# A change to a kernel

A Trainium2 kernel in Tile for eight cores. Each change is traced through the code before it is run; then its result is given, and at the end why.

## The inputs

From the reference program:

~~~python
kernel_name = 'mk_adaln_d1_jaxref_r4_478657'
~~~

The reference program's inputs, by name, type and shape, before any split over the cores:

~~~text
L0_attn_x: bfloat16 [8, 1024, 256]
L0_attn_W_in: bfloat16 [256, 512]
L0_attn_b_in: bfloat16 [512]
L0_attn_conv_w: bfloat16 [256, 1, 4]
L0_attn_conv_b: bfloat16 [256]
L0_attn_W_bc: bfloat16 [256, 32]
L0_attn_b_bc: bfloat16 [32]
L0_attn_W_dt: bfloat16 [256, 256]
L0_attn_b_dt: bfloat16 [256]
L0_attn_A_log: bfloat16 [256, 16]
L0_attn_D: bfloat16 [256]
L0_attn_W_out: bfloat16 [256, 256]
L0_attn_b_out: bfloat16 [256]
L0_attn_ln_g: bfloat16 [256]
L0_attn_ln_b: bfloat16 [256]
L0_ffn_ln_g: bfloat16 [256]
L0_ffn_ln_b: bfloat16 [256]
L0_ffn_aw1: bfloat16 [256, 1024]
L0_ffn_ab1: bfloat16 [1024]
L0_ffn_aw2: bfloat16 [1024, 256]
L0_ffn_ab2: bfloat16 [256]
L0_ffn_gate_w: bfloat16 [256, 6]
L0_ffn_gate_b: bfloat16 [6]
L0_ffn_ew1: bfloat16 [6, 256, 512]
L0_ffn_eb1: bfloat16 [6, 512]
L0_ffn_ew2: bfloat16 [6, 512, 256]
L0_ffn_eb2: bfloat16 [6, 256]
L0_ffn_gens: bfloat16 [4, 256, 256]
L0_ffn_gc_w: bfloat16 [512, 1]
L0_ffn_gc_b: bfloat16 [1]
L0_c: bfloat16 [8, 256]
L0_wmod: bfloat16 [256, 1536]
~~~

## The kernel

This version passes the check below. Parts that the changes do not touch are left out, as marked.

~~~python
import math
import concourse.bass as bass
import concourse.tile as tile
from concourse import masks, mybir
F32 = mybir.dt.float32
FH = mybir.dt.float16
FR = mybir.dt.float32r
BF = mybir.dt.bfloat16
A = mybir.AluOpType
AF = mybir.ActivationFunctionType
PSUM = bass.MemoryType.PSUM
CHUNKS = [256, 384, 256, 128]
LA = 2
GRP = 4
T = 1024
D = 256
E = 6
NS = 16
NG = 4
NQ = NS // NG
EPS = 1e-5
EXPM_SQ = 2
EXPM_Q = 6
def input_shard_spec():
    return {
        "L0_attn_x": (("core_a", "core_b", "hbm"), None, None),
        "L0_c": (("core_a", "core_b", "hbm"), None),
        "L0_ffn_gens": (("core_a", "core_b"), None, None),
    }
def kernel(tc, ins, outs):
    nc = tc.nc
    out = outs[0]
    I = {k[3:]: v for k, v in ins.items()}
    from contextlib import ExitStack
    with ExitStack() as es:
        const = es.enter_context(tc.tile_pool(name="const", bufs=1))
        work = es.enter_context(tc.tile_pool(name="work", bufs=1))
        ps = es.enter_context(tc.tile_pool(name="ps", bufs=1, space=PSUM))
        def ct(shape, dt, name):
            return const.tile(shape, dt, name=name)
        def row_bc(name, n, parts=128, eng=None):
            t = ct([parts, n], BF, "rb_" + name)
            src = I[name]
            ap = src[:] if len(src.shape) == 1 else src[:, :].rearrange("a b -> (a b)")
            (eng or nc.sync).dma_start(out=t[:], in_=ap[None, :].broadcast_to([parts, n]))
            return t
        def col(name, k, parts=128, eng=None):
            t = ct([parts, k], BF, "c_" + name)
            src = I[name]
            ap = src[:] if len(src.shape) == 1 else src[:, :].rearrange("a b -> (a b)")
            (eng or nc.sync).dma_start(out=t[:], in_=ap.rearrange("(k p) -> p k", p=parts))
            return t
        bounds = []
        t0 = 0
# ... lines 55 to 58 left out
        NC = len(CHUNKS)
        S = [dict() for _ in CHUNKS]
        nt0 = CHUNKS[0] // 128
        sched = es.enter_context(tc.manual_schedule())
        xt = ct([128, 8, D], BF, "xt")
        xr = I["attn_x"][0, :, :].rearrange("(j p) d -> p j d", p=128)
        nc.sync.dma_start(out=xt[:, 0:nt0, :], in_=xr[:, 0:nt0, :])
        ccol = ct([128, 2], BF, "ccol")
        nc.sync.dma_start(out=ccol[:], in_=I["c"][0, :].rearrange("(k p) -> p k", p=128))
        w_in = work.tile([128, 2, 2 * D], BF, name="w_in", tag="h2", bufs=1)
        winr = I["attn_W_in"][:, :].rearrange("(k p) m -> p k m", p=128)
        nc.sync.dma_start(out=w_in[:, :, 0:D], in_=winr[:, :, 0:D])
        cwb = work.tile([128, D, 4], BF, name="cwb", tag="he", bufs=3)
        nc.sync.dma_start(
            out=cwb[:].rearrange("p c k -> p (c k)"),
            in_=I["attn_conv_w"][:, :, :].rearrange("c o k -> (c o k)")[None, :].broadcast_to([128, 4 * D]),
        )
        a_log = ct([128, 2, NS], BF, "a_log")
        nc.sync.dma_start(out=a_log[:], in_=I["attn_A_log"][:, :].rearrange("(k p) n -> p k n", p=128))
        wmod = work.tile([128, 2, 6 * D], BF, name="wmod", tag="ha", bufs=2)
        wmr = I["wmod"][:, :].rearrange("(k p) m -> p k m", p=128)
        nc.sync.dma_start(out=wmod[:, :, 0 : 2 * D], in_=wmr[:, :, 0 : 2 * D])
        cw5 = ct([5, D], BF, "cw5")
        cb5 = ct([5, D], BF, "cb5")
        nc.vector.memset(cw5[:], 0.0)
        nc.vector.memset(cb5[:], 0.0)
        with nc.allow_non_contiguous_dma(reason="tiny transposed conv taps"):
            nc.sync.dma_start(out=cw5[0:4, :], in_=I["attn_conv_w"][:, :, :].rearrange("c o k -> (o k) c"))
        nc.sync.dma_start(out=cb5[4:5, :], in_=I["attn_conv_b"][:][None, :])
        bin5 = row_bc("attn_b_in", 2 * D, parts=5)
        w_bc = ct([128, 2, 32], BF, "w_bc")
        nc.sync.dma_start(out=w_bc[:], in_=I["attn_W_bc"][:, :].rearrange("(k p) m -> p k m", p=128))
        b_bc = col("attn_b_bc", 1, parts=32)
        w_dt = ct([128, 2, D], BF, "w_dt")
        nc.sync.dma_start(out=w_dt[:], in_=I["attn_W_dt"][:, :].rearrange("(k p) m -> p k m", p=128))
        b_dt = col("attn_b_dt", 2)
        nc.sync.dma_start(out=xt[:, nt0:8, :], in_=xr[:, nt0:8, :])
        nc.sync.dma_start(out=w_in[:, :, D:], in_=winr[:, :, D:])
        d_col = col("attn_D", 2)
        gens = ct([128, 2, D], BF, "gens")
        epst = ct([128, 1], F32, "epst")
        nc.gpsimd.memset(epst[:], EPS)
        mhalf = ct([128, 1], F32, "mhalf")
        nc.gpsimd.memset(mhalf[:], -0.5)
        mone = ct([128, 1], F32, "mone")
        nc.gpsimd.memset(mone[:], -1.0)
        ebase = ct([128, 1], F32, "ebase")
        nc.gpsimd.memset(ebase[:], math.e)
        wz = work.tile([128, 512], BF, name="wz", tag="mT", bufs=1)
        nc.vector.memset(wz[:], 0.0)
        def warm(n):
            p = ps.tile([128, 512], F32, name="warm", tag="moe0", bufs=1)
            for i in range(n):
                nc.tensor.matmul(p[:], wz[:, 0:128], wz[:], start=True, stop=True)
        idf = ct([128, 128], F32, "idf")
        masks.make_identity(nc, idf[:])
        idb = ct([128, 128], BF, "idb")
        nc.gpsimd.tensor_copy(idb[:], idf[:])
        ones = ct([1, 512], BF, "ones")
        nc.gpsimd.memset(ones[:], 1.0)
        ind5 = ct([5, 516], BF, "ind5")
        nc.gpsimd.memset(ind5[:], 1.0)
        nc.gpsimd.affine_select(
            out=ind5[:], in_=ind5[:], compare_op=A.is_ge, fill=0.0, base=-3, pattern=[[1, 516]], channel_multiplier=1
        )
        n1T = ct([128, 2, 4 + T], BF, "n1T")
        nc.gpsimd.memset(n1T[:, :, 0:4], 0.0)
        hlast = ct([128, 2, NQ, NG], BF, "hlast")
        def mm(shape, dt=F32, name="mm"):
            return ps.tile(shape, dt, name=name, tag="mm", bufs=2)
        def w_(shape, dt, name, bufs=1):
            return work.tile(shape, dt, name=name, tag=name, bufs=bufs)
        def rstd_of(mv, nt, name):
            rs = w_([128, nt], F32, "rs_" + name, 4 if name == "1" else 1)
            nc.gpsimd.tensor_tensor(rs[:], mv[:, :, 1], epst[:].broadcast_to([128, nt]), A.add)
            nc.gpsimd.tensor_tensor(rs[:], rs[:], mhalf[:].broadcast_to([128, nt]), A.pow)
            return rs
        def stats(src, nt, name):
            st = w_([128, nt, 6], F32, "st_" + name)
            mv = w_([128, nt, 2], F32, "mv_" + name, 4 if name == "1" else 1)
            for j in range(nt):
                nc.vector.bn_stats(st[:, j], src[j])
            for j in range(nt):
                nc.vector.bn_aggr(mv[:, j], st[:, j])
            return mv
        sc = ct([128, 2], BF, "sc")
        nc.scalar.activation(sc[:], ccol[:], AF.Silu)
        an = ct([128, 2, NS], F32, "an")
        nc.scalar.activation(an[:], a_log[:], AF.Exp)
        sil = ct([128, 1], BF, "sil")
        nc.scalar.activation(sil[:], sc[:, 0:1], AF.Silu)
        warm(11)
        modc = mm([128, 4], name="modc")
        for i in range(4):
            for k in range(2):
                nc.tensor.matmul(
                    modc[:, i : i + 1], wmod[:, k, i * 128 : (i + 1) * 128], sc[:, k : k + 1],
                    start=(k == 0), stop=(k == 1),
                )
        mc = ct([128, 4], F32, "mc")
        wk = work.tile([128, 4, 2, D], BF, name="wk", tag="wb", bufs=1)
        bias5 = ct([5, D], BF, "bias5")
        F0 = {}
        def front_ln(ci):
            t0, tn = bounds[ci]
            nt = tn // 128
            j0 = t0 // 128
            mv = stats([xt[:, j0 + j, :] for j in range(nt)], nt, "1")
            F0[ci] = (mv, rstd_of(mv, nt, "1"))
        def front_n1(ci):
            t0, tn = bounds[ci]
            nt = tn // 128
            j0 = t0 // 128
            mv, rs = F0[ci]
            n1 = w_([128, nt, D], BF, "n1")
            for j in range(nt):
                nc.vector.tensor_scalar(
                    n1[:, j], xt[:, j0 + j], mv[:, j, 0:1], rs[:, j : j + 1], A.subtract, A.mult
                )
            pt = mm([128, 2, tn], BF, name="ptr")
            for j in range(nt):
                for k in range(2):
                    nc.tensor.transpose(pt[:, k, j * 128 : (j + 1) * 128], n1[:, j, k * 128 : (k + 1) * 128], idb[:])
            F0[ci] = pt
        def front_h(ci):
            t0, tn = bounds[ci]
            pt = F0[ci]
            for k in range(2):
                nc.vector.tensor_scalar(
                    n1T[:, k, 4 + t0 : 4 + t0 + tn], pt[:, k], mc[:, 2 + k : 3 + k], mc[:, k : k + 1], A.mult, A.add
                )
        def front_conv_mm(ci, tags=(None, None)):
            t0, tn = bounds[ci]
            s = S[ci]
            s["pc"] = []
            for cti in range(2):
                if tags[cti] is None:
                    p = mm([128, tn], name="pconv")
                else:
                    p = ps.tile([128, tn], F32, name="pconv", tag=tags[cti], bufs=2 if tags[cti] == "hid" else 1)
                cs = slice(cti * 128, (cti + 1) * 128)
                for k in range(2):
                    for tap in range(4):
                        o = 4 + t0 - 3 + tap
                        nc.tensor.matmul(
                            p[:], wk[:, tap, k, cs], n1T[:, k, o : o + tn], start=(tap == 0 and k == 0), stop=False
                        )
                nc.tensor.matmul(p[:], bias5[:, cs], ind5[:, min(t0, 4) : min(t0, 4) + tn], start=False, stop=True)
                s["pc"].append(p)
        def front_silu(ci):
            t0, tn = bounds[ci]
            s = S[ci]
            xc = ct([128, 2, tn], BF, f"xc{ci}")
            for cti in range(2):
                nc.scalar.activation(xc[:, cti], s["pc"][cti][:], AF.Silu)
            s["xc"] = xc
        def front_bc(ci):
            t0, tn = bounds[ci]
            s = S[ci]
            p = mm([32, tn], name="pbc")
            for k in range(2):
                nc.tensor.matmul(p[:], w_bc[:, k], s["xc"][:, k], start=(k == 0), stop=(k == 1))
            s["pbc"] = p
        def front_bc2(ci):
            t0, tn = bounds[ci]
            s = S[ci]
            p = s["pbc"]
            bc = w_([32, tn], BF, "bc")
            nc.vector.tensor_scalar(bc[:], p[:], b_bc[:, 0:1], None, A.add)
            bcd = nc.dram_tensor(f"bcd{ci}", [32, tn], BF)
            nc.sync.dma_start(out=bcd[:, :], in_=bc[:])
            s["bcd"] = bcd
        def front_gate(ci):
            t0, tn = bounds[ci]
            s = S[ci]
            sg = ct([128, 2, tn], BF, f"sg{ci}")
            for cti in range(2):
                p = mm([128, tn], name="pgate")
                cs = slice(D + cti * 128, D + (cti + 1) * 128)
                nc.tensor.matmul(p[:], bin5[0:1, cs], ones[:, 0:tn], start=True, stop=False)
                for k in range(2):
                    nc.tensor.matmul(p[:], w_in[:, k, cs], n1T[:, k, 4 + t0 : 4 + t0 + tn], start=False, stop=(k == 1))
                nc.scalar.activation(sg[:, cti], p[:], AF.Silu)
            s["sg"] = sg
        def front_dt(ci):
            t0, tn = bounds[ci]
            s = S[ci]
            xc = s["xc"]
            dt_ = ct([128, 2, tn], F32, f"dt{ci}")
            for cti in range(2):
                p = mm([128, tn], name="pdt")
                for k in range(2):
                    nc.tensor.matmul(
                        p[:], w_dt[:, k, cti * 128 : (cti + 1) * 128], xc[:, k], start=(k == 0), stop=(k == 1)
                    )
                nc.scalar.activation(dt_[:, cti], p[:], AF.Softplus, bias=b_dt[:, cti : cti + 1])
            s["dt"] = dt_
        def front_u(ci, ueng):
            t0, tn = bounds[ci]
            s = S[ci]
            u = ct([128, 2, tn], BF, f"u{ci}")
            for cti in range(2):
                ueng.tensor_tensor(u[:, cti], s["dt"][:, cti], s["xc"][:, cti], A.mult)
            s["u"] = u
        U = [(ci, nq, cti) for ci in range(NC) for nq in range(NQ) for cti in range(2)]
        UD = [dict() for _ in U]
        NU = len(U)
        def bcload(gi):
            ci, nq, cti = U[gi]
            t0, tn = bounds[ci]
            b = w_([128, 2, NG, tn], BF, "BC", 3)
            for q in range(2):
                r0 = q * 16 + nq * NG
                nc.sync.dma_start(
                    out=b[:, q].rearrange("p n t -> p (n t)"),
                    in_=S[ci]["bcd"][r0 : r0 + NG, :]
                    .rearrange("n t -> (n t)")[None, :]
                    .broadcast_to([128, NG * tn]),
                )
            UD[gi]["BC"] = UD[gi + 1]["BC"] = b
        def exps(gi):
            ci, nq, cti = U[gi]
            t0, tn = bounds[ci]
            dA = w_([128, NG, tn + 2], FH, "dA", 2 * GRP)
            nc.vector.memset(dA[:, :, 0:2], 0.0)
            for n in range(NG):
                nn = nq * NG + n
                nc.scalar.activation(dA[:, n, 2:], S[ci]["dt"][:, cti], AF.Exp, scale=an[:, cti, nn : nn + 1])
            UD[gi]["dA"] = dA
        def ubmul(gi, eng, half=None):
            ci, nq, cti = U[gi]
            t0, tn = bounds[ci]
            BC = UD[gi]["BC"]
            if half in (None, 0):
                uB = w_([128, NG, tn + 2], BF, "uB", 4)
                UD[gi]["uB"] = uB
                if ci == 0:
                    nc.gpsimd.memset(uB[:, :, 0:2], 0.0)
                else:
                    nc.gpsimd.memset(uB[:, :, 0:1], 0.0)
                    nc.gpsimd.tensor_copy(uB[:, :, 1], hlast[:, cti, nq])
            uB = UD[gi]["uB"]
            ns = slice(0, NG) if half is None else slice(half * NG // 2, (half + 1) * NG // 2)
            nn = NG if half is None else NG // 2
            eng.tensor_tensor(
                uB[:, ns, 2:], BC[:, 0, ns], S[ci]["u"][:, cti][:, None, :].broadcast_to([128, nn, tn]), A.mult
            )
        def scan(gi):
            ci, nq, cti = U[gi]
            t0, tn = bounds[ci]
            h = w_([128, NG, tn + 2], BF, "h", 2)
            d = UD[gi]
            nc.vector.tensor_tensor_scan(
                h[:].rearrange("p n t -> p (n t)"),
                d["dA"][:].rearrange("p n t -> p (n t)"),
                d["uB"][:].rearrange("p n t -> p (n t)"),
# ... lines 315 to 319 left out
        def carry(gi):
            ci, nq, cti = U[gi]
            if ci + 1 < NC:
                nc.gpsimd.tensor_copy(hlast[:, cti, nq], UD[gi]["h"][:, :, CHUNKS[ci] + 1])
        def gmul(gi):
            d = UD[gi]
            nc.vector.tensor_tensor(d["uB"][:, :, 2:], d["h"][:, :, 2:], d["BC"][:, 1], A.mult)
        def ysum(gi):
            ci, nq, cti = U[gi]
            t0, tn = bounds[ci]
            s = S[ci]
            if nq == 0:
                p = ps.tile([128, tn], F32, name="py", tag="py", bufs=2)
                s.setdefault("py", []).append(p)
                nc.tensor.matmul(p[:], diagd[:, cti], s["xc"][:, cti], start=True, stop=False)
            p = s["py"][cti]
            for n in range(NG):
                nc.tensor.matmul(
                    p[:], idb[:], UD[gi]["uB"][:, n, 2:], start=False, stop=(nq == NQ - 1 and n == NG - 1)
                )
            UD[gi].clear()
        W = {}
        def late_loads():
            nc.sync.dma_start(out=gens[:], in_=I["ffn_gens"][0, :, :].rearrange("(k p) m -> p k m", p=128))
            nc.sync.dma_start(out=wmod[:, :, 2 * D :], in_=wmr[:, :, 2 * D :])
            W["w_out"] = ct([128, 2, D], BF, "w_out")
            nc.sync.dma_start(out=W["w_out"][:], in_=I["attn_W_out"][:, :].rearrange("(k p) m -> p k m", p=128))
            W["b_out"] = row_bc("attn_b_out", D, parts=1)
            W["alng"] = row_bc("attn_ln_g", D)
            W["alnb"] = row_bc("attn_ln_b", D)
            W["flng"] = col("ffn_ln_g", 2)
            W["flnb"] = col("ffn_ln_b", 2)
            W["gate_w"] = ct([128, 2, E], BF, "gate_w")
            nc.sync.dma_start(out=W["gate_w"][:], in_=I["ffn_gate_w"][:, :].rearrange("(k p) m -> p k m", p=128))
            W["gate_b"] = row_bc("ffn_gate_b", E, parts=1)
            W["ab1"] = col("ffn_ab1", 8)
            W["eb1"] = ct([128, 24], BF, "eb1")
            nc.sync.dma_start(out=W["eb1"][:], in_=I["ffn_eb1"][:, :].rearrange("e (k p) -> p (e k)", p=128))
            W["ab2"] = row_bc("ffn_ab2", D, parts=1)
            W["gcr"] = row_bc("ffn_gc_w", 2 * D)
            W["gcb"] = row_bc("ffn_gc_b", 1, parts=1)
            W["eb2"] = ct([E, D], BF, "eb2")
            nc.sync.dma_start(out=W["eb2"][:], in_=I["ffn_eb2"][:, :])
            W["aw2"] = ct([128, 8, D], BF, "aw2")
            nc.sync.dma_start(out=W["aw2"][:], in_=I["ffn_aw2"][:, :].rearrange("(k p) m -> p k m", p=128))
        def late_loads2():
            W["aw1"] = ct([128, 2, 4 * D], BF, "aw1")
            nc.sync.dma_start(out=W["aw1"][:], in_=I["ffn_aw1"][:, :].rearrange("(k p) m -> p k m", p=128))
            W["ew1"] = ct([128, E, 2, 512], BF, "ew1")
            W["ew2"] = ct([128, E, 4, D], BF, "ew2")
            for e in range(E):
                nc.sync.dma_start(
                    out=W["ew1"][:, e], in_=I["ffn_ew1"][e, :, :].rearrange("(k p) m -> p k m", p=128)
                )
        def late_loads3():
            for e in range(E):
                nc.sync.dma_start(
                    out=W["ew2"][:, e], in_=I["ffn_ew2"][e, :, :].rearrange("(k p) m -> p k m", p=128)
                )
        P = {}
        modr = ct([128, 6, D], BF, "modr")
        screp = ct([128, 2, 128], BF, "screp")
        def prep_mod(i):
            if i == 1:
                nc.vector.tensor_copy(screp[:], sc[:, :, None].broadcast_to([128, 2, 128]))
            p = mm([128, 512], name="modp")
            for k in range(2):
                nc.tensor.matmul(
                    p[:], screp[:, k], wmod[:, k, i * 512 : (i + 1) * 512], start=(k == 0), stop=(k == 1)
                )
            P[f"modp{i}"] = p
        def prep_mod2(i):
                p = P.pop(f"modp{i}")
                nc.vector.tensor_copy(modr[:, 2 * i : 2 * i + 2, :].rearrange("p a b -> p (a b)"), p[:])
        def clampsign(row, name):
            pos = ct([128, D], BF, name + "_p")
            sgn = w_([128, D], BF, "cl_s")
            nc.vector.tensor_scalar(sgn[:], row, 0.0, 2.0, A.is_ge, A.mult)
            nc.vector.tensor_scalar(sgn[:], sgn[:], -1.0, None, A.add)
            nc.vector.tensor_tensor(pos[:], row, sgn[:], A.mult)
            nc.vector.tensor_scalar(pos[:], pos[:], 0.25, None, A.max)
            nc.vector.tensor_tensor(pos[:], pos[:], sgn[:], A.mult)
            return pos
        def prep_tail():
            ga = clampsign(modr[:, 2], "ga")
            gb = clampsign(modr[:, 5], "gb")
            gag = ct([128, D], BF, "gag")
            gab = ct([128, D], BF, "gab")
            nc.vector.tensor_tensor(gag[:], ga[:], W["alng"][:], A.mult)
            nc.vector.tensor_tensor(gab[:], ga[:], W["alnb"][:], A.mult)
            cb1 = ct([128, D], BF, "cb1")
            nc.vector.tensor_scalar(cb1[:], modr[:, 4], 1.0, None, A.add)
            fl = ct([128, 4], F32, "fl")
            nc.vector.tensor_copy(fl[:, 0:2], W["flng"][:])
            nc.vector.tensor_copy(fl[:, 2:4], W["flnb"][:])
            P.update(gag=gag, gab=gab, cb1=cb1, gb=gb, fl=fl)
        def prep_z(part):
            if part == 0:
                P["vz"] = ct([128, 8], F32, "vz")
                P["junk"] = ct([128, D], BF, "junk")
            vz, junk = P["vz"], P["junk"]
            aw2, gcr = W["aw2"], W["gcr"]
            for m in range(4 * part, 4 * part + 4):
                nc.vector.tensor_tensor_reduce(
                    junk[:], aw2[:, m], gcr[:, 0:D], 1.0, 0.0, A.mult, A.add, vz[:, m : m + 1]
                )
            if part == 0:
                return
            vzb = ct([128, 8], BF, "vzb")
            nc.vector.tensor_copy(vzb[:], vz[:])
            zb = ct([1, 1], F32, "zb")
            nc.vector.tensor_tensor_reduce(junk[0:1, :], W["ab2"][:], gcr[0:1, 0:D], 1.0, 0.0, A.mult, A.add, zb[:])
            zbb = ct([1, 1], BF, "zbb")
            nc.vector.tensor_tensor(zbb[:], zb[:], W["gcb"][:], A.add)
            ab2g = ct([1, D], BF, "ab2g")
            nc.vector.tensor_tensor(ab2g[:], W["ab2"][:], P["gb"][0:1, :], A.mult)
            P.update(vzb=vzb, zbb=zbb, ab2g=ab2g)
        def prep_aw2(half):
            aw2 = W["aw2"]
            hs = slice(half * 2, half * 2 + 2)
            nc.gpsimd.tensor_tensor(aw2[:, hs], aw2[:, hs], P["gb"][:, None, :].broadcast_to([128, 2, D]), A.mult)
        def expm():
            exbuf = work.tile([128, 8, 2, D], FR, name="exbuf", tag="every", bufs=1)
# ... lines 443 to 445 left out
            idr = work.tile([128, 128], FR, name="idr", tag="tmp", bufs=2)
# ... lines 447 to 449 left out
            top = work.tile([128, 128], F32, name="etop", tag="tmp", bufs=2)
# ... lines 451 to 454 left out
            def transp(src, ident):
                p = mm([128, 2, D], name="ptr32")
                for i in range(2):
                    for k in range(2):
                        nc.tensor.matmul(
                            p[:, i, k * 128 : (k + 1) * 128], src[:, k, i * 128 : (i + 1) * 128], ident,
                            start=True, stop=True,
                        )
                return p
            def prod(lT, r, diag=None):
                p = mm([128, 2, D], name="pprod")
                for i in range(2):
                    for k in range(2):
                        nc.tensor.matmul(
                            p[:, i], lT[:, k, i * 128 : (i + 1) * 128], r[:, k], start=(k == 0),
                            stop=(k == 1 and diag is None),
                        )
                    if diag is not None:
                        nc.tensor.matmul(
                            p[:, i, i * 128 : (i + 1) * 128], idr[:], diag, start=False, stop=True
                        )
                return p
            p = transp(gens, idb[:])
            cT = cf[2 * EXPM_Q - 1] * sB
            nc.vector.tensor_scalar(X, gens[:], cT, None, A.mult)
# ... lines 480 to 496 left out
            for sidx in range(EXPM_SQ):
                last = sidx == EXPM_SQ - 1
                if last:
# ... lines 500 to 502 left out
                    )
                else:
                    Yn, YT = Y, cbuf
                p = prod(XT, X)
# ... lines 507 to 511 left out
                X, XT = Yn, YT
            ev = work.tile([128, 8, 4 * D], BF, name="ev", tag="every", bufs=1)
# ... lines 514 to 521 left out
            def E_(i, tr):
                return ev[:, 2 * i, (2 * D if tr else 0) : (4 * D if tr else 2 * D)].rearrange(
                    "p (k d) -> p k d", k=2
                )
            V = E_(3, False)
            for i in (2, 1, 0):
# ... lines 528 to 531 left out
                V = Vn
# ... lines 533 to 539 left out
            rg = ct([128, 2, D], BF, "rg")
            nc.vector.tensor_tensor(rg[:], V[:], P["gb"][:, None, :].broadcast_to([128, 2, D]), A.mult)
            P.update(rzb=rzb, rg=rg)
        def ln_steps(ci):
# ... lines 544 to 546 left out
            s = S[ci]
            bcx = lambda r: r[:, None, :].broadcast_to([128, nt, D])
            xb = xt[:, j0 : j0 + nt]
            def l0():
                y2 = work.tile([128, 2, tn], BF, name="y2", tag="mT", bufs=1)
                for cti in range(2):
                    nc.vector.tensor_tensor(y2[:, cti], s["py"][cti][:], s["sg"][:, cti], A.mult)
                s["y2"] = y2
                nc.gpsimd.tensor_tensor(xb, xb, bcx(P["gab"]), A.add)
            def l1():
                y2 = s["y2"]
                s["pr"] = []
                for jp in range((nt + 1) // 2):
                    js = list(range(jp * 2, min(nt, jp * 2 + 2)))
                    pr = mm([128, 2, D], name="pr")
                    for jj, j in enumerate(js):
                        ts = slice(j * 128, (j + 1) * 128)
# ... lines 564 to 566 left out
                        for k in range(2):
                            nc.tensor.matmul(
                                pr[:, jj, k * 128 : (k + 1) * 128],
                                n1T[:, k, 4 + t0 + j * 128 : 4 + t0 + (j + 1) * 128],
                                idb[:],
                                start=False,
                                stop=(k == 1),
                            )
                        s["pr"].append(pr[:, jj])
            def l2():
                s["mv2"] = stats(s["pr"], nt, "2")
                s["rs2"] = rstd_of(s["mv2"], nt, "2")
            def l3():
                n2 = w_([128, nt, D], BF, "n1")
                for j in range(nt):
                    nc.vector.tensor_scalar(
                        n2[:, j], s["pr"][j], s["mv2"][:, j, 0:1], s["rs2"][:, j : j + 1], A.subtract, A.mult
                    )
                x1 = w_([128, nt, D], BF, "x1", 2)
                nc.vector.tensor_tensor(x1[:], n2[:], bcx(P["gag"]), A.mult)
                nc.vector.tensor_tensor(x1[:], x1[:], xb, A.add)
                s["mv3"] = stats([x1[:, j] for j in range(nt)], nt, "3")
                s["rs3"] = rstd_of(s["mv3"], nt, "3")
                s["x1"] = x1
            def l4():
                x1 = s["x1"]
                h2 = w_([128, nt, D], BF, "h2")
                for j in range(nt):
                    nc.vector.tensor_scalar(
                        h2[:, j], x1[:, j], s["mv3"][:, j, 0:1], s["rs3"][:, j : j + 1], A.subtract, A.mult
                    )
                nc.vector.tensor_tensor(h2[:], h2[:], bcx(P["cb1"]), A.mult)
                nc.vector.tensor_tensor(h2[:], h2[:], bcx(modr[:, 3]), A.add)
                s["mv4"] = stats([h2[:, j] for j in range(nt)], nt, "4")
                s["rs4"] = rstd_of(s["mv4"], nt, "4")
                s["h2"] = h2
            def l5():
                h2, x1 = s["h2"], s["x1"]
                n4 = w_([128, nt, D], BF, "n1")
                for j in range(nt):
                    nc.vector.tensor_scalar(
                        n4[:, j], h2[:, j], s["mv4"][:, j, 0:1], s["rs4"][:, j : j + 1], A.subtract, A.mult
                    )
                pt = mm([128, 2, tn], BF, name="ptr4")
                for j in range(nt):
                    for k in range(2):
                        nc.tensor.transpose(
                            pt[:, k, j * 128 : (j + 1) * 128], n4[:, j, k * 128 : (k + 1) * 128], idb[:]
                        )
                s["pt"] = pt
            def l6():
                h2, x1 = s["h2"], s["x1"]
                n4T = w_([128, 2, tn], BF, "n4T", 2)
                fl = P["fl"]
                for k in range(2):
                    nc.vector.tensor_scalar(
                        n4T[:, k], s["pt"][:, k], fl[:, k : k + 1], fl[:, 2 + k : 3 + k], A.mult, A.add
                    )
                s.update(n4T=n4T, base=x1)
            def l7():
                h2, x1 = s["h2"], s["x1"]
                nc.gpsimd.tensor_tensor(h2[:], h2[:], bcx(P["gb"]), A.mult)
                nc.gpsimd.tensor_tensor(x1[:], h2[:], x1[:], A.add)
            return [l0, l1, l2, l3, l4, l5, l6, l7]
        def ffn_fns(ci):
            t0, tn = bounds[ci]
            nt = tn // 128
            s = S[ci]
            def logits():
                n4T = s["n4T"]
                pl = mm([128, nt, 8], name="pl")
                for j in range(nt):
                    nc.tensor.matmul(pl[:, j, 0:E], ones[:, 0:128], W["gate_b"][:], start=True, stop=False)
# ... lines 640 to 647 left out
            def route1():
# ... lines 649 to 654 left out
                ex_, e1, p1, th = (df[:, :, i] for i in range(4))
                bc1 = lambda c: c[:].broadcast_to([128, nt])
                g = nc.gpsimd
                g.tensor_tensor(e1, mx[:, :, 1], mx[:, :, 0], A.subtract)
# ... lines 659 to 664 left out
                w2 = w_([128, nt, E], F32, "w2")
                b3 = lambda a: a[:, :, None].broadcast_to([128, nt, E])
                nc.vector.tensor_tensor(w1[:], lg[:, :, 0:E], b3(mx[:, :, 0]), A.is_ge)
                nc.vector.tensor_tensor(w2[:], lg[:, :, 0:E], b3(mx[:, :, 1]), A.is_ge)
                s.update(df=df, w1=w1, w2=w2)
            def route2():
                w1, w2 = s["w1"], s["w2"]
                b3 = lambda a: a[:, :, None].broadcast_to([128, nt, E])
                nc.vector.tensor_tensor(w1[:], w1[:], b3(s["df"][:, :, 3]), A.mult)
                nc.vector.tensor_tensor(w2[:], w2[:], b3(s["df"][:, :, 0]), A.mult)
                wtk = w_([128, nt, E], BF, "wtk")
                nc.vector.tensor_tensor(wtk[:], w1[:], w2[:], A.add)
                pw = mm([E, tn], BF, name="pw")
                for j in range(nt):
                    nc.tensor.transpose(pw[:, j * 128 : (j + 1) * 128], wtk[:, j], idb[:])
                s["pw"] = pw
            def route3():
                wT = w_([E, tn], BF, "wT", 2)
                nc.vector.tensor_copy(wT[:], s["pw"][:])
                wd = nc.dram_tensor(f"wd{ci}", [E, tn], BF)
                nc.sync.dma_start(out=wd[:, :], in_=wT[:])
                wb = w_([128, E, tn], BF, "wb")
                nc.sync.dma_start(
                    out=wb[:].rearrange("p n t -> p (n t)"),
                    in_=wd[:, :].rearrange("n t -> (n t)")[None, :].broadcast_to([128, E * tn]),
                )
                s.update(wT=wT, wb=wb)
            def abel(lo, hi):
                for m in range(lo, hi):
                    if m == 0:
                        s["ha"] = work.tile([128, 8, tn], BF, name="ha", tag="ha", bufs=2)
                    p = ps.tile([128, tn], F32, name="phid", tag="hid", bufs=2)
                    for k in range(2):
                        nc.tensor.matmul(
                            p[:], W["aw1"][:, k, m * 128 : (m + 1) * 128], s["n4T"][:, k], start=(k == 0),
                            stop=(k == 1),
                        )
                    nc.scalar.activation(s["ha"][:, m], p[:], AF.Gelu, bias=W["ab1"][:, m : m + 1])
            def hid(e):
                he = work.tile([128, 4, tn], BF, name="he", tag="he", bufs=3)
                s.setdefault("he", {})[e] = he
                for m in range(4):
                    p = ps.tile([128, tn], F32, name="phid", tag="hid", bufs=2)
                    for k in range(2):
                        nc.tensor.matmul(
                            p[:], W["ew1"][:, e, k, m * 128 : (m + 1) * 128], s["n4T"][:, k], start=(k == 0),
                            stop=(k == 1),
                        )
                    nc.scalar.activation(he[:, m], p[:], AF.Gelu, bias=W["eb1"][:, e * 4 + m : e * 4 + m + 1])
            def wmul(e, eng=None):
                he = s["he"][e]
                (eng or nc.vector).tensor_tensor(
                    he[:], he[:], s["wb"][:, e][:, None, :].broadcast_to([128, 4, tn]), A.mult
                )
            def second(e):
                he = s["he"][e]
                if e == 0:
                    s["pm"] = [ps.tile([128, tn], F32, name=f"pm{i}", tag=f"moe{i}", bufs=1) for i in range(2)]
# ... lines 723 to 727 left out
                    for i in range(2):
                        nc.tensor.matmul(
                            s["pm"][i][:], W["ew2"][:, e, m, i * 128 : (i + 1) * 128], he[:, m], start=False,
                            stop=(e == E - 1 and m == 3),
                        )
            def fin_m():
                mT = w_([128, 2, tn], BF, "mT")
                for i in range(2):
                    nc.scalar.copy(mT[:, i], s["pm"][i][:])
                s["mT"] = mT
                s["ot"] = w_([128, nt, D], BF, "ot", 2)
                s["tz"] = w_([128, nt, 3], F32, "tz", 2)
                s["pa"] = {}
            def fin_a(j):
                mT = s["mT"]
                ha = s["ha"]
                ts = slice(j * 128, (j + 1) * 128)
                pz = mm([128, 1], name="pz")
                nc.tensor.matmul(pz[:], ones[:, 0:128], P["zbb"][:], start=True, stop=False)
                pa = ps.tile([128, 2, D], F32, name="pa", tag="hid", bufs=2)
                nc.tensor.matmul(pa[:, 0], ones[:, 0:128], P["ab2g"][:], start=True, stop=False)
                for m in range(8):
                    nc.tensor.matmul(pa[:, 0], ha[:, m, ts], W["aw2"][:, m], start=False, stop=(m == 7))
                    nc.tensor.matmul(pz[:], ha[:, m, ts], P["vzb"][:, m : m + 1], start=False, stop=False)
                for k in range(2):
                    nc.tensor.matmul(pa[:, 1], mT[:, k, ts], P["rg"][:, k], start=(k == 0), stop=(k == 1))
                    nc.tensor.matmul(pz[:], mT[:, k, ts], P["rzb"][:, k : k + 1], start=False, stop=(k == 1))
                tz = s["tz"]
                nc.scalar.activation(tz[:, j, 0:1], pz[:], AF.Tanh, scale=0.5)
                s["pa"][j] = pa
            def fin_b(j):
                tz = s["tz"]
                pa = s["pa"][j]
                nc.vector.tensor_scalar(tz[:, j, 1:2], tz[:, j, 0:1], 0.5, 0.5, A.mult, A.add)
                nc.vector.tensor_scalar(tz[:, j, 2:3], tz[:, j, 0:1], -0.5, 0.5, A.mult, A.add)
                tmp = w_([128, D], BF, "tmp", 2)
                nc.vector.scalar_tensor_tensor(tmp[:], pa[:, 0], tz[:, j, 2:3], s["base"][:, j], A.mult, A.add)
                nc.vector.scalar_tensor_tensor(s["ot"][:, j], pa[:, 1], tz[:, j, 1:2], tmp[:], A.mult, A.add)
            def send():
                every = w_([128, 8, nt * D], BF, "every")
                mine = s["ot"][:].rearrange("p a b -> p (a b)")
                with tc.collective(replica_groups=[list(range(8))], shared_outs=[every[:]], sems=1) as cc:
                    (recv,) = cc.sems
                    inc = cc.remote_dma_broadcast_einops(every[:], mine, remote_sem=recv, repeat="R p f -> S p R f")
                    cc.wait_inc(recv, inc, acquire=[every[:]])
                for r in range(8):
                    nc.sync.dma_start(
                        out=out[r, t0 : t0 + tn, :].rearrange("(j p) d -> p j d", p=128),
                        in_=every[:, r].rearrange("p (j d) -> p j d", j=nt),
                    )
            class Fns:
                pass
            f = Fns()
            f.logits, f.route1, f.route2, f.route3 = logits, route1, route2, route3
            f.abel, f.hid, f.wmul, f.second = abel, hid, wmul, second
            f.fin_m, f.fin_a, f.fin_b, f.send, f.nt = fin_m, fin_a, fin_b, send, nt
            return f
        diagd = ct([128, 2, 128], BF, "diagd")
        def wkmul(k, eng):
            eng.tensor_tensor(
                wk[:, :, k],
                w_in[:, k, 0:D][:, None, :].broadcast_to([128, 4, D]),
                cwb[:].rearrange("p c k -> p k c"),
                A.mult,
            )
        front_ln(0)
        front_n1(0)
        wkmul(0, nc.vector)
        wkmul(1, nc.gpsimd)
        nc.vector.tensor_copy(mc[:, 0:2], modc[:, 0:2])
        nc.vector.tensor_scalar(mc[:, 2:4], modc[:, 2:4], 1.0, None, A.add)
        warm(2)
        front_h(0)
        nc.vector.tensor_tensor(bias5[:], bin5[:, 0:D], cw5[:], A.mult)
        nc.vector.tensor_tensor(bias5[:], bias5[:], cb5[:], A.add)
        front_conv_mm(0)
        front_silu(0)
        nc.vector.tensor_scalar(an[:], an[:], -1.0, None, A.mult)
        for c in range(1, NC):
            front_ln(c)
        front_bc(0)
        front_bc2(0)
        bcload(0)
        bcload(2)
        front_dt(0)
        late_loads()
        front_n1(1)
        front_u(0, nc.vector)
        front_h(1)
        front_n1(2)
        front_h(2)
        front_conv_mm(1, ("hid", "hid"))
        for gi in range(2 * GRP):
            exps(gi)
        ubmul(0, nc.vector)
        ubmul(1, nc.gpsimd)
        BG = {}
        def at(slot, pos, *fns):
            BG.setdefault((slot, pos), []).extend(fns)
        at(0, 1, lambda: front_conv_mm(2, ("moe0", "moe1")), late_loads2)
        at(0, 1, lambda: front_n1(3))
        at(0, 2, lambda: front_h(3))
        for k in range(2):
            at(0, 2, lambda k=k: nc.gpsimd.tensor_tensor(
                diagd[:, k], idb[:], d_col[:, k : k + 1].broadcast_to([128, 128]), A.mult))
        at(1, 0, lambda: prep_mod(1))
        at(1, 2, lambda: prep_mod2(1))
        at(1, 2, lambda: prep_mod(2))
        at(2, 1, lambda: prep_mod2(2))
        at(2, 2, prep_tail)
        at(2, 0, lambda: front_conv_mm(3), lambda: [front_silu(c) for c in range(1, NC)], late_loads3)
        at(3, 0, lambda: front_bc(1))
        at(3, 1, lambda: front_bc2(1), lambda: [front_gate(c) for c in range(2)])
        at(4, 0, lambda: [front_gate(c) for c in range(2, NC)])
        at(4, 1, lambda: [front_dt(c) for c in range(1, NC)])
        at(5, 0, lambda: [front_bc(c) for c in range(2, NC)])
        at(5, 1, lambda: [front_bc2(c) for c in range(2, NC)])
        at(5, 2, lambda: front_u(1, nc.gpsimd))
        at(6, 1, lambda: prep_z(0))
        at(7, 1, lambda: prep_z(1))
        at(7, 2, lambda: front_u(2, nc.gpsimd), lambda: front_u(3, nc.gpsimd))
        for i in range(4):
            at(9 + i, 2, lambda i=i: prep_aw2(i))
        ex = expm()
        for i in range(25):
            at(3 + i // 2, 2 * (i % 2), lambda: next(ex, None))
        FN = [ffn_fns(ci) for ci in range(NC)]
        LS = [ln_steps(ci) for ci in range(NC)]
        def lane(ci):
            b = 8 * (ci + 1)
            f = FN[ci]
            L = LS[ci]
            q = lambda fn, *a: (lambda: fn(*a))
            at(b, 1, L[0], L[1])
            at(b + 1, 0, L[2])
            at(b + 1, 1, L[3])
            at(b + 2, 0, L[4])
            at(b + 2, 1, L[5])
            at(b + 3, 0, L[6], f.logits)
            at(b + 3, 1, f.route1, q(f.abel, 0, 4))
            at(b + 3, 2, q(f.abel, 4, 8), L[7])
            at(b + 4, 0, f.route2)
            at(b + 4, 1, f.route3)
            if ci + 2 < NC:
                at(b + 6, 1, q(f.hid, 0))
                at(b + 6, 2, q(f.hid, 1))
                at(b + 7, 0, q(f.wmul, 0), q(f.second, 0), q(f.hid, 2))
                at(b + 7, 1, q(f.wmul, 1), q(f.second, 1), q(f.hid, 3))
                at(b + 8, 0, q(f.wmul, 2), q(f.second, 2))
                at(b + 9, 0, q(f.wmul, 3), q(f.second, 3))
                at(b + 10, 1, q(f.hid, 4))
                at(b + 10, 2, q(f.hid, 5))
                at(b + 11, 1, q(f.wmul, 4), q(f.second, 4))
                at(b + 12, 0, q(f.wmul, 5), q(f.second, 5), f.fin_m)
                pos = [(b + 12 + i // 3, i % 3) for i in range(1, 9)]
                for j in range(f.nt):
                    at(*pos[j], q(f.fin_a, j))
                    at(*pos[j + 1], q(f.fin_b, j))
                at(b + 15, 2, f.send)
            else:
                at(b + 4, 2, q(f.hid, 0))
                at(b + 5, 1, q(f.hid, 1))
                at(b + 6, 1, q(f.hid, 2))
                at(b + 7, 0, q(f.wmul, 0), q(f.second, 0))
        for ci in range(NC - 1):
            lane(ci)
        expsched = {6: range(8, 12)}
        for gi in range(8, NU, 4):
            expsched[gi] = range(gi + 4, min(gi + 8, NU))
        def run(gi, pos):
            for f in BG.pop((gi, pos), []):
                f()
        for gi in range(NU):
            for k in expsched.get(gi, ()):
                exps(k)
            if gi > 0:
                carry(gi - 1)
                ysum(gi - 1)
            if gi + LA < NU:
                ubmul(gi + LA, nc.gpsimd, 0)
            run(gi, 0)
            if gi + LA < NU:
                ubmul(gi + LA, nc.gpsimd, 1)
            scan(gi)
            run(gi, 1)
            if gi + 4 < NU and gi % 2 == 0:
                bcload(gi + 4)
            gmul(gi)
            run(gi, 2)
        for key in sorted(BG):
            run(*key)
        f, L, p = FN[NC - 1], LS[NC - 1], FN[NC - 2]
        ysum(NU - 1)
        L[0]()
        L[1]()
        p.wmul(1)
        p.second(1)
        p.hid(3)
        L[2]()
        p.wmul(2)
        p.second(2)
        p.hid(4)
        L[3]()
        p.wmul(3)
        p.second(3)
        p.hid(5)
        L[4]()
        p.wmul(4)
        p.second(4)
        L[5]()
        p.wmul(5)
        p.second(5)
        p.fin_m()
        L[6]()
        f.logits()
        f.abel(0, 4)
        f.route1()
        p.fin_a(0)
        f.route2()
        f.abel(4, 8)
        p.fin_b(0)
        f.route3()
        L[7]()
        for j in range(1, p.nt):
            p.fin_a(j)
            p.fin_b(j)
        p.send()
        for e in range(E):
            f.hid(e)
            f.wmul(e)
            if e:
                f.second(e - 1)
# ... lines 960 to 966 left out
~~~

## The check

Each version is built for the chip and then run in the instruction-level simulator with its race detector on. The run must end, and the outputs must be finite and agree with the reference within bounds. A version can fail by a data race, a semaphore race, a deadlock, NaN or inf, wrong values, a read of memory that it has not written, or a refusal by the build. The simulator fills memory that was never written with NaN and refuses most reads of bytes that still belong to an earlier tile. Tile gives a tile its slot at its first write; tiles of one tag take their slots in the order in which the code first writes them, while other ready work may be reordered; a deadlock over slots is found when the kernel is built.

## Change 1, to the kernel above

~~~diff
--- before.py
+++ after.py
@@ -124,8 +124,8 @@
         n1T = ct([128, 2, 4 + T], BF, "n1T")
         nc.gpsimd.memset(n1T[:, :, 0:4], 0.0)
         hlast = ct([128, 2, NQ, NG], BF, "hlast")
-        def mm(shape, dt=F32, name="mm"):
-            return ps.tile(shape, dt, name=name, tag="mm", bufs=2)
+        def mm(shape, dt=F32, name="mm", tag="mm"):
+            return ps.tile(shape, dt, name=name, tag=tag, bufs=1 if tag.startswith("moe") else 2)
         def w_(shape, dt, name, bufs=1):
             return work.tile(shape, dt, name=name, tag=name, bufs=bufs)
         def rstd_of(mv, nt, name):
@@ -165,7 +165,7 @@
             j0 = t0 // 128
             mv = stats([xt[:, j0 + j, :] for j in range(nt)], nt, "1")
             F0[ci] = (mv, rstd_of(mv, nt, "1"))
-        def front_n1(ci):
+        def front_n1(ci, tag="mm"):
             t0, tn = bounds[ci]
             nt = tn // 128
             j0 = t0 // 128
@@ -175,7 +175,7 @@
                 nc.vector.tensor_scalar(
                     n1[:, j], xt[:, j0 + j], mv[:, j, 0:1], rs[:, j : j + 1], A.subtract, A.mult
                 )
-            pt = mm([128, 2, tn], BF, name="ptr")
+            pt = mm([128, 2, tn], BF, name="ptr", tag=tag)
             for j in range(nt):
                 for k in range(2):
                     nc.tensor.transpose(pt[:, k, j * 128 : (j + 1) * 128], n1[:, j, k * 128 : (k + 1) * 128], idb[:])
@@ -187,15 +187,12 @@
                 nc.vector.tensor_scalar(
                     n1T[:, k, 4 + t0 : 4 + t0 + tn], pt[:, k], mc[:, 2 + k : 3 + k], mc[:, k : k + 1], A.mult, A.add
                 )
-        def front_conv_mm(ci, tags=(None, None)):
+        def front_conv_mm(ci, tags=("mm", "mm")):
             t0, tn = bounds[ci]
             s = S[ci]
             s["pc"] = []
             for cti in range(2):
-                if tags[cti] is None:
-                    p = mm([128, tn], name="pconv")
-                else:
-                    p = ps.tile([128, tn], F32, name="pconv", tag=tags[cti], bufs=2 if tags[cti] == "hid" else 1)
+                p = mm([128, tn], name="pconv", tag=tags[cti])
                 cs = slice(cti * 128, (cti + 1) * 128)
                 for k in range(2):
                     for tap in range(4):
@@ -228,25 +225,25 @@
             bcd = nc.dram_tensor(f"bcd{ci}", [32, tn], BF)
             nc.sync.dma_start(out=bcd[:, :], in_=bc[:])
             s["bcd"] = bcd
-        def front_gate(ci):
+        def front_gate(ci, tags=("mm", "mm")):
             t0, tn = bounds[ci]
             s = S[ci]
             sg = ct([128, 2, tn], BF, f"sg{ci}")
             for cti in range(2):
-                p = mm([128, tn], name="pgate")
+                p = mm([128, tn], name="pgate", tag=tags[cti])
                 cs = slice(D + cti * 128, D + (cti + 1) * 128)
                 nc.tensor.matmul(p[:], bin5[0:1, cs], ones[:, 0:tn], start=True, stop=False)
                 for k in range(2):
                     nc.tensor.matmul(p[:], w_in[:, k, cs], n1T[:, k, 4 + t0 : 4 + t0 + tn], start=False, stop=(k == 1))
                 nc.scalar.activation(sg[:, cti], p[:], AF.Silu)
             s["sg"] = sg
-        def front_dt(ci):
+        def front_dt(ci, tags=("mm", "mm")):
             t0, tn = bounds[ci]
             s = S[ci]
             xc = s["xc"]
             dt_ = ct([128, 2, tn], F32, f"dt{ci}")
             for cti in range(2):
-                p = mm([128, tn], name="pdt")
+                p = mm([128, tn], name="pdt", tag=tags[cti])
                 for k in range(2):
                     nc.tensor.matmul(
                         p[:], w_dt[:, k, cti * 128 : (cti + 1) * 128], xc[:, k], start=(k == 0), stop=(k == 1)
@@ -790,6 +787,7 @@
                 cwb[:].rearrange("p c k -> p k c"),
                 A.mult,
             )
+        TG = [("mm", "mm"), ("hid", "hid"), ("moe0", "moe1"), ("py", "py"), ("mm", "mm"), ("hid", "hid")]
         front_ln(0)
         front_n1(0)
         wkmul(0, nc.vector)
@@ -800,52 +798,55 @@
         front_h(0)
         nc.vector.tensor_tensor(bias5[:], bin5[:, 0:D], cw5[:], A.mult)
         nc.vector.tensor_tensor(bias5[:], bias5[:], cb5[:], A.add)
-        front_conv_mm(0)
+        front_conv_mm(0, TG[0])
         front_silu(0)
-        nc.vector.tensor_scalar(an[:], an[:], -1.0, None, A.mult)
         for c in range(1, NC):
             front_ln(c)
-        front_bc(0)
-        front_bc2(0)
-        bcload(0)
-        bcload(2)
-        front_dt(0)
-        late_loads()
-        front_n1(1)
-        front_u(0, nc.vector)
-        front_h(1)
-        front_n1(2)
-        front_h(2)
-        front_conv_mm(1, ("hid", "hid"))
+        for c in range(1, NC):
+            front_n1(c, TG[c][0])
+            front_h(c)
+            if c == 1:
+                front_bc(0)
+            front_conv_mm(c, TG[c])
+            front_silu(c)
+            if c == 1:
+                front_bc2(0)
+                bcload(0)
+                bcload(2)
+                late_loads()
+        for c in range(NC):
+            front_gate(c, TG[c])
+        nc.vector.tensor_scalar(an[:], an[:], -1.0, None, A.mult)
+        for c in range(NC):
+            front_dt(c, TG[c])
+            if c == 0:
+                front_u(0, nc.vector)
+                ubmul(0, nc.vector)
+                ubmul(1, nc.gpsimd)
+        for c in range(1, NC):
+            front_bc(c)
         for gi in range(2 * GRP):
             exps(gi)
-        ubmul(0, nc.vector)
-        ubmul(1, nc.gpsimd)
+        for k in range(2):
+            nc.gpsimd.tensor_tensor(diagd[:, k], idb[:], d_col[:, k : k + 1].broadcast_to([128, 128]), A.mult)
+        prep_mod(1)
+        front_bc2(1)
+        prep_mod2(1)
+        prep_mod(2)
+        for c in range(2, NC):
+            front_bc2(c)
+        prep_mod2(2)
+        late_loads2()
+        prep_tail()
         BG = {}
         def at(slot, pos, *fns):
             BG.setdefault((slot, pos), []).extend(fns)
-        at(0, 1, lambda: front_conv_mm(2, ("moe0", "moe1")), late_loads2)
-        at(0, 1, lambda: front_n1(3))
-        at(0, 2, lambda: front_h(3))
-        for k in range(2):
-            at(0, 2, lambda k=k: nc.gpsimd.tensor_tensor(
-                diagd[:, k], idb[:], d_col[:, k : k + 1].broadcast_to([128, 128]), A.mult))
-        at(1, 0, lambda: prep_mod(1))
-        at(1, 2, lambda: prep_mod2(1))
-        at(1, 2, lambda: prep_mod(2))
-        at(2, 1, lambda: prep_mod2(2))
-        at(2, 2, prep_tail)
-        at(2, 0, lambda: front_conv_mm(3), lambda: [front_silu(c) for c in range(1, NC)], late_loads3)
-        at(3, 0, lambda: front_bc(1))
-        at(3, 1, lambda: front_bc2(1), lambda: [front_gate(c) for c in range(2)])
-        at(4, 0, lambda: [front_gate(c) for c in range(2, NC)])
-        at(4, 1, lambda: [front_dt(c) for c in range(1, NC)])
-        at(5, 0, lambda: [front_bc(c) for c in range(2, NC)])
-        at(5, 1, lambda: [front_bc2(c) for c in range(2, NC)])
-        at(5, 2, lambda: front_u(1, nc.gpsimd))
+        at(1, 2, lambda: front_u(1, nc.gpsimd))
+        at(2, 2, late_loads3)
+        at(3, 2, lambda: front_u(2, nc.gpsimd))
+        at(5, 2, lambda: front_u(3, nc.gpsimd))
         at(6, 1, lambda: prep_z(0))
         at(7, 1, lambda: prep_z(1))
-        at(7, 2, lambda: front_u(2, nc.gpsimd), lambda: front_u(3, nc.gpsimd))
         for i in range(4):
             at(9 + i, 2, lambda i=i: prep_aw2(i))
         ex = expm()
@@ -891,7 +892,7 @@
                 at(b + 7, 0, q(f.wmul, 0), q(f.second, 0))
         for ci in range(NC - 1):
             lane(ci)
-        expsched = {6: range(8, 12)}
+        expsched = {4: range(8, 12)}
         for gi in range(8, NU, 4):
             expsched[gi] = range(gi + 4, min(gi + 8, NU))
         def run(gi, pos):
~~~

### Trace

1. The hunks in order.
   - `mm` gains a `tag` argument, with `bufs=1` for the moe tags and 2 otherwise.
   - `front_n1`, `front_conv_mm`, `front_gate` and `front_dt` take tags, and `TG` names mm, hid, moe0/moe1 and py.
   - The prologue now runs LN, conv, silu, gate and dt of all chunks. It then runs `front_bc(1..3)`, exps 0..7, diagd, `prep_mod`/`prep_mod2`, `front_bc2(1..3)`, `late_loads2` and `prep_tail`.
   - The matching `at` entries go. `front_u(1..3)` move to slots 1, 3 and 5, and `late_loads3` to (2,2).
   - `expsched` starts at slot 4 instead of 6.

2. PSUM space. The tags are mm 2, hid 2, moe0 1, moe1 1 and py 2, which is 8 tiles of one bank each. The PSUM page gives 8 banks of 2 KiB. The largest new tile is `pt` for chunk 1, 2·384 BF = 1536 bytes, and `pconv` at 384 F32 is 1536 bytes too. Both fit in one bank. The bufs match the other uses: `py` 2, `hid` 2, `moe0` 1.

3. Do the front tiles stall on their tags?
   - c=1: `pt` takes a hid slot and `front_h(1)` reads it before `front_conv_mm(1)`. The two `pconv` take the free slot and then the one `pt` left.
   - c=2: `pt` on moe0 follows the `warm` tiles, which only the PE writes. `front_h(2)` reads it before `pconv` 0 takes moe0; `pconv` 1 takes moe1.
   - c=3: py behaves as hid does.
   Every `front_silu(c)` stands before the `front_gate(c, TG[c])` that reuses the tag, and each gate or dt tile is read by the activation written right after it. No wait there points forward in the code.

4. mm up to the end of `front_dt`. `pbc` 0 is written at c=1 and read by `front_bc2(0)` in the same trip. Then gate 0 and dt 0 use two tiles each, read by ScalarE at once. Both mm slots are free or draining once `front_dt(0)` is done.

5. Are reads supplied?
   - `bcload(0)` and `bcload(2)` follow `front_bc2(0)`, which sets `bcd`.
   - `front_dt(0)` and `front_u(0)` precede `ubmul(0)`.
   - `an` is negated by VectorE before `exps(0)`.
   - `prep_mod(1)` reads wmod columns 512:1024, loaded by `late_loads`.
   - `prep_tail` reads `W["alng"]`, `W["flng"]` (both from `late_loads`) and `modr` 4 and 5 from `prep_mod2(2)`.
   - `late_loads3` at slot 2 finds `W["ew2"]` made by `late_loads2`.
   - diagd is written before `ysum(0)` at gi=1.
   - n1T taps reach three columns back into the previous chunk, which the earlier `front_h` wrote.

6. dA slots. `w_([128, NG, tn + 2], FH, "dA", 2 * GRP)` gives 8. Exps 0..7 fill them. `exps(8..11)` at gi=4 need dA 0..3, and scans 0..3 stand earlier. At gi=8, exps 12..15 need dA 4..7, after scans 4..7. At gi=12, 16..19 need 8..11, again scanned. `dt` of chunk 1 exists by then.

7. u and BC timing. `ubmul(8)` comes at gi=6, after `front_u(1)` at (1,2). `ubmul(16)` at gi=14 follows (3,2), and `ubmul(24)` at gi=22 follows (5,2). `bcload(8)` at gi=4 reads `bcd1`, written in the prologue. That part closes.

8. mm after `front_dt`. The code writes, in order on the PE:
   - `for c in range(1, NC): front_bc(c)` gives pbc1, pbc2, pbc3.
   - `prep_mod(1)` gives modp1.
   - `prep_mod(2)` gives modp2.
   All five use tag mm, which has two slots. The readers, all on VectorE, stand in this order: `front_bc2(1)`, `prep_mod2(1)`, `front_bc2(2)`, `front_bc2(3)`, `prep_mod2(2)`. Can two slots carry that?

9. By hand, slots A and B.
   - pbc1 takes A and pbc2 takes B.
   - pbc3 needs a slot. The first release is A, by the `tensor_scalar` of `front_bc2(1)`, which stands later in the code but on another engine. VectorE before it holds the dA memsets and the `screp` copy, none of which waits for pbc3. With queues that run in parallel, `front_bc2(1)` runs and pbc3 takes A.
   - modp1 now needs a slot. B holds pbc2, read by `front_bc2(2)`, and A holds pbc3, read by `front_bc2(3)`.
   - The next VectorE instruction in code order is `nc.vector.tensor_copy(modr[:, 2 * i : ...], p[:])` of `prep_mod2(1)`, which reads modp1.
   - `front_bc2(2)` and `front_bc2(3)` stand behind it on VectorE.
   So modp1's first matmul waits for `front_bc2(2)` or `(3)`, these wait behind `prep_mod2(1)`, and that waits for modp1. In code order the cycle is closed.

10. Can anything open it? Another mm slot would, but `mm` gives 2 for every tag but moe. Writing modp1 before pbc3 would not be allowed, since tiles of one tag keep code order. Letting `front_bc2(2)` pass `prep_mod2(1)` on VectorE would open it: it needs pbc2, which is ready, and the `bc` slot, which frees when the store of bc1 ends. Other ready work may be reordered in general. Here, however, the whole body runs under `sched = es.enter_context(tc.manual_schedule())`, whose name says that the written order is the schedule. The hardware gives no help, since the PSUM page calls VectorE's queue strict FIFO.

11. Comparison with the removed order. Before, `prep_mod(1)` at (1,0) was read at (1,2) before `prep_mod(2)` was written. `front_bc(1)` at (3,0) was read at (3,1), and only `front_bc(2)` and `(3)` were open together, with their readers adjacent. No printed reader of a later mm tile stood in front of the reader of an earlier one. The steps of `expm` between them are partly left out and decide nothing here, as they now start after this point.

12. Remaining places. The gate and dt matmuls keep start and stop flags per tile in its own bank, so no two accumulation groups share a zero region. The Pool work added (`diagd`, `ubmul(1)`) touches only SBUF, as the PSUM page requires of GpSimd. Tile supplies the semaphores, and nothing is removed from the `send` collective. `prep_tail` and later work sit behind the stuck VectorE instruction and cannot run first.

13. Weighing. Data, space, tag sizes, dA, BC and u all close. The one fault is the mm order: three pbc tiles and modp1 are open over two slots, while `prep_mod2(1)` stands in front of the readers that would free one. With each engine in written order it is certain, and met at build time as a slot deadlock. Only a reorder of VectorE work by the scheduler would avoid it. The forecast is a deadlock.

Verdict before the run: it deadlocks (chance of passing: 24 in 100).

### Result

The version deadlocked.

~~~text
concourse.bass_interp.DeadlockException: Deadlock detected!
Tile modp_567 (needed by I-568, InstMatmult from kernel.py::384) is waiting for a slot of tag 'mm' of pool 'ps' (bufs=2); all of that tag's slots are held by pbc_510, pbc_513.
Tile dA_707 (needed by I-709, InstActivation from kernel.py::283) is waiting for a slot of tag 'dA' (without tag= or offset=, a tile's tag is its name) of pool 'work' (bufs=8); all of that tag's slots are held by dA_516, dA_522, dA_528, dA_534, dA_540, dA_546, dA_552, dA_558.
If the tiles on a line above must be live at the same time, raise bufs= for their tag or give some of them another tag.
Core 0, ins I-569, InstMatmult from kernel.py::384 deadlocked waiting for instruction I-568, InstMatmult from kernel.py::384 to start in instruction I-569
Core 0, ins I-573, InstTensorCopy from kernel.py::390 deadlocked waiting for instruction I-569, InstMatmult from kernel.py::384 to complete in instruction I-573
Core 0, ins I-575, InstMatmult from kernel.py::384 deadlocked waiting for instruction I-569, InstMatmult from kernel.py::384 to start in instruction I-575
Core 0, ins I-578, InstTensorScalarPtr from kernel.py::224 deadlocked waiting for instruction I-573, InstTensorCopy from kernel.py::390 to start in instruction I-578
Core 0, ins I-579, InstDMACopy from kernel.py::226 deadlocked waiting for instruction I-578, InstTensorScalarPtr from kernel.py::224 to complete in instruction I-579
Core 0, ins I-581, InstTensorScalarPtr from kernel.py::224 deadlocked waiting for instruction I-578, InstTensorScalarPtr from kernel.py::224 to start in instruction I-581
Core 0, ins I-582, InstDMACopy from kernel.py::226 deadlocked waiting for instruction I-581, InstTensorScalarPt
~~~

## Trying a fix

Step 9 found it: modp_567 is modp1, and pbc_510 and pbc_513 are pbc2 and pbc3. I-578 and I-581, their readers, queue behind I-573, the copy of `prep_mod2(1)`. The dA_707 line is downstream. The readers must stand before that copy.

~~~diff
--- before.py
+++ after.py
@@ -830,10 +830,9 @@
         for k in range(2):
             nc.gpsimd.tensor_tensor(diagd[:, k], idb[:], d_col[:, k : k + 1].broadcast_to([128, 128]), A.mult)
+        for c in range(1, NC):
+            front_bc2(c)
         prep_mod(1)
-        front_bc2(1)
         prep_mod2(1)
         prep_mod(2)
-        for c in range(2, NC):
-            front_bc2(c)
         prep_mod2(2)
         late_loads2()
~~~

VectorE now reads pbc1, pbc2 and pbc3 before the `screp` copy and the modp copies, so both mm slots empty without waiting for modp1. The single `bc` slot waits only for stores whose Sync predecessors are ready. No tile or byte is added. dA 8 to 11 should follow scans 0 to 3. The remaining risk is a fault later in the loop, hidden so far, likely in the left-out `expm` steps. Chance of passing: 86 in 100.

The patched version passed the check.

The run confirms the patched reader order for this check; the patched version was not run on a chip. The patch cures the deadlock: with the three pbc reads in front, both mm slots free without modp1. It gives up copying modp1 before the chunk 2 and 3 bias adds, and keeps the rest of the regrouped prologue. Giving modp1 another tag would be another place to mend, which no run tested.

## Why change 1 failed

The rule is that a tag's first writes keep code order, so, where an engine keeps its written order, a tile that finds every slot held by tiles still to be read needs one whose reader does not stand behind its own on that engine. The two slots come from the code; the message shows VectorE keeping written order. Before the change, modp1 was read at (1,2), and `front_bc(1)` to `front_bc(3)` ran from (3,0) on.

On a chip. The build stops while the instructions are being ordered, so no program exists and nothing reaches a chip.

The trace in hindsight. Steps 8 and 9 decided it and hold. The result settles the doubt of step 10: VectorE kept its written order, which the trace had inferred from the name `manual_schedule`. The slot counts of step 2 (8 banks) and the dA count of step 6 agree with the code; the ninth dA waits in the message because the scans cannot be reached. Step 11 is false in one point: in the old order modp 2, written at (1,2) and read at (2,1), was not yet read in code order when `front_conv_mm(3)` wrote its `pconv` tiles, which used tag mm by default, and their reader `front_silu(3)` at (2,0) stood in front of `prep_mod2(2)` in the code. That did no harm, since `front_silu` runs on ScalarE and does not wait behind VectorE's reader of modp 2. The patched version passed, so this check found no second fault behind the first.

To carry over. When stages are regrouped so that several producers of one tag run before their readers, list the tag's tiles in write order and the readers in their engine's order. Whatever `bufs` is, check that for each tile that finds all slots held, some slot is freed by readers that do not wait behind that tile's own reader on the same engine.
